# A change to a kernel

A Trainium2 kernel in raw Bass. Each change is traced through the code before it is run; then its result is given, and at the end why.

## The inputs

From the reference program:

~~~python
kernel_name = 'mk_seq_preln_d1_jaxref_r8_3dfc24'
~~~

The reference program's inputs, by name, type and shape:

~~~text
L0_attn_x: float32 [4, 1024, 256]
L0_attn_Wq: float32 [256, 256]
L0_attn_Wk: float32 [256, 256]
L0_attn_Wv: float32 [256, 256]
L0_attn_Wo: float32 [256, 256]
L0_attn_Wb: float32 [256, 16]
L0_ffn_gate_w: float32 [8, 256]
L0_ffn_w_gate: float32 [8, 256, 176]
L0_ffn_w_up: float32 [8, 256, 176]
L0_ffn_w_down: float32 [8, 176, 256]
L0_ffn_sw_gate: float32 [256, 704]
L0_ffn_sw_up: float32 [256, 704]
L0_ffn_sw_down: float32 [704, 256]
L0_ffn_shared_gate_w: float32 [256, 1]
~~~

## The kernel

This version passes the check below. Parts that the changes do not touch are left out, as marked.

~~~python
from contextlib import ExitStack
import concourse.bass as bass
import numpy as np
from concourse import mybir
from concourse.alu_op_type import AluOpType as ALU
F32 = mybir.dt.float32
BF16 = mybir.dt.bfloat16
F32R = mybir.dt.float32r
ACT = mybir.ActivationFunctionType
AX = mybir.AxisListType.X
P = 128
NB, N, D, H, HD = 4, 1024, 256, 16, 16
CT = 32
NC = N // CT
SUB = 16
NQ = N // P
NG = H // 4
E, I, IS = 8, 176, 704
# ... lines 19 to 21 left out
GP = 4
# ... lines 23 to 33 left out
def flat(ap):
    return ap.rearrange("p a b -> p (a b)")
def bc(ap, axis, n):
    shape = list(ap.shape)
    shape.insert(axis, n)
    return ap.unsqueeze(axis).broadcast_to(shape)
def hold(engine, semaphore, value, held):
    engine.wait_ge(semaphore, value)
    engine.sem_inc(held, 1)
def load_constants(nc, m):
# ... lines 44 to 51 left out
    with nc.Block() as block:
        @block.sync
        def _(sp):
            for k in range(4):
                for b in range(NB):
                    sp.dma_start(m.x[32 * b:32 * b + 32, 8 * k:8 * k + 8, :],
                                 m.x_in[b].rearrange("(c i) d -> i c d", i=CT)[:, 8 * k:8 * k + 8, :]) \
                        .then_inc(m.x_loaded[k], 16)
        @block.scalar
        def _(act):
            for dst, src in loads:
                act.dma_start(dst, src).then_inc(m.const_loaded, 16)
            act.wait_ge(m.ln_ready, NC + 2)
            nc.scalar.activation(m.rstd[:], m.rstd[:], ACT.Sqrt).then_inc(m.ln_sqrt, 1)
        @block.vector
        def _(dve):
# ... lines 68 to 83 left out
def projections(nc, m):
    bank = m.bank
    with nc.Block() as block:
        @block.vector
        def _(dve):
            with dve.Fori(0, NC // 2) as cc:
                for u in range(2):
# ... lines 91 to 99 left out
                    for w in range(2):
                        cos = bc(m.cosq[:, bass.ds(c, 1), :].rearrange("p a e -> p (a e)"), 1, 2 * H)
                        sin = bc(m.sinq[:, bass.ds(c, 1), :].rearrange("p a e -> p (a e)"), 1, 2 * H)
                        nc.vector.tensor_tensor(m.rc[:, u, :, w, :], qk[:, :, w, :], cos, ALU.mult).then_inc(m.p_rot, 1)
                        nc.vector.tensor_tensor(m.rs[:, u, :, w, :], qk[:, :, 1 - w, :], sin, ALU.mult).then_inc(m.p_rot, 1)
        @block.gpsimd
        def _(pool):
            with pool.Fori(0, NC // 2) as cc:
                for u in range(2):
                    c = cc * 2 + u
                    pool.wait_ge(m.p_rot, 4 * c + 9)
                    for i in range(2):
                        out = (m.q[:, bass.ds(c, 1), :] if i == 0 else m.kv[:, bass.ds(c, 1), 0, :]) \
                            .rearrange("p a (h w e) -> p (a h) w e", h=H, w=2)
                        hs = slice(H * i, H * i + H)
                        for w, op in ((0, ALU.subtract), (1, ALU.add)):
                            last = nc.gpsimd.tensor_tensor(
                                out[:, :, w, :], m.rc[:, u, hs, w, :], m.rs[:, u, hs, w, :], op)
                    last.then_inc(m.p_rope, 1)
        @block.tensor
        def _(pe):
            with pe.Fori(0, NC // 2) as cc:
                for u in range(2):
                    c = cc * 2 + u
                    pe.wait_ge(m.p_xn, c + 1)
                    pe.wait_ge(m.p_xte, c + 1)
# ... lines 126 to 128 left out
                    last.then_inc(m.p_xt, 1)
                    pe.wait_ge(m.p_xte, c + 2)
                    pe.wait_ge(m.p_rot, 4 * c + 1)
                    pe.wait_ge(m.p_v, c + 1)
# ... lines 133 to 140 left out
        def _(act):
            with act.Fori(0, NC // 2) as cc:
                for u in range(2):
                    c = cc * 2 + u
                    act.wait_ge(m.p_xt, c + 2)
                    nc.scalar.copy(flat(m.xnt[:, u, :, :]), bank(0)[:, 0:D]).then_inc(m.p_xte, 1)
                    act.wait_ge(m.p_qk, c + 1)
                    nc.scalar.copy(m.kv[:, bass.ds(c, 1), 1, :].rearrange("p a d -> p (a d)"), bank(4)[:, 0:D])
                    nc.scalar.copy(m.beta[:, bass.ds(c, 1), :].rearrange("p a h -> p (a h)"),
                                   bank(4)[:, D:D + H]).then_inc(m.p_v, 1)
def normalise_keys(nc, m):
    k_all = m.kv[:, :, 0, :].rearrange("p c (h e) -> p c h e", h=H)
    with nc.Block() as block:
        @block.vector
        def _(dve):
            nc.vector.tensor_scalar(m.q[:, :, :], m.q[:, :, :], HD ** -0.5, None, ALU.mult).then_inc(m.k_q, 1)
            sq = m.sq[:].rearrange("p c (h e) -> p c h e", h=H)
            for j in range(4):
                cs = slice(8 * j, 8 * j + 8)
                nc.vector.tensor_tensor(m.sq[:, cs, :], m.kv[:, cs, 0, :], m.kv[:, cs, 0, :],
                                        ALU.mult).then_inc(m.k_sq, 1)
            for j in range(4):
                cs = slice(8 * j, 8 * j + 8)
                dve.wait_ge(m.k_sq, j + 1)
                nc.vector.tensor_reduce(m.rn[:, cs, :], sq[:, cs], AX, ALU.add).then_inc(m.k_ss, 1)
            dve.wait_ge(m.k_ss, 4)
            nc.vector.tensor_scalar(m.rn[:], m.rn[:], 1e-6, None, ALU.add).then_inc(m.k_ss, 1)
# ... lines 168 to 170 left out
            nc.vector.tensor_scalar(m.beta[:], m.beta[:], 1.0, None, ALU.add).then_inc(m.k_beta, 1)
            dve.wait_ge(m.k_beta, 1)
            nc.vector.reciprocal(m.beta[:], m.beta[:]).then_inc(m.k_beta, 1)
            dve.wait_ge(m.k_beta, 2)
            nc.vector.tensor_scalar(m.beta[:], m.beta[:], 2.0, None, ALU.mult).then_inc(m.k_beta, 1)
            dve.wait_ge(m.k_ss, 6)
            for j in range(4):
                cs = slice(8 * j, 8 * j + 8)
                for c in range(8 * j, 8 * j + 8):
                    last = nc.vector.tensor_tensor(k_all[:, c], k_all[:, c], bc(m.rn[:, c, :], 2, HD), ALU.mult)
                last.then_inc(m.k_norm, 1)
            dve.wait_ge(m.k_beta, 3)
            for s in range(2):
                nc.vector.tensor_scalar(m.beta_half[:, s, :], m.beta[:].rearrange("p c h -> p (c h)"),
                                        m.rowmask[:, s:s + 1], None, ALU.mult).then_inc(m.k_beta, 1)
            nc.vector.transpose(m.beta_lane[:], m.beta[:].rearrange("p c h -> p (c h)")).then_inc(m.k_lane, 1)
            dve.wait_ge(m.k_lane, 1)
            nc.vector.tensor_scalar(m.beta_lane[:], m.beta_lane[:], -1.0, None, ALU.mult).then_inc(m.k_lane, 1)
        @block.scalar
        def _(act):
            act.wait_ge(m.k_ss, 5)
            nc.scalar.activation(m.rn[:], m.rn[:], ACT.Sqrt).then_inc(m.k_sqrt, 1)
            nc.scalar.activation(m.beta[:], m.beta[:], ACT.Exp, scale=-1.0).then_inc(m.k_sqrt, 1)
        @block.gpsimd
        def _(pool):
            pool.wait_ge(m.k_beta, 3)
            for j in range(4):
                pool.wait_ge(m.k_norm, j + 1)
                for c in range(8 * j, 8 * j + 8):
                    last = nc.gpsimd.tensor_tensor(
                        m.sq[:, c, :].rearrange("p (h e) -> p h e", h=H), k_all[:, c],
                        bc(m.beta[:, c, :], 2, HD), ALU.mult)
                last.then_inc(m.k_kb, 1)
        @block.sync
        def _(sp):
            sp.wait_ge(m.k_q, 1)
            sp.dma_start(m.q_dram, m.q[:]).then_inc(m.k_stored, 16)
            for j in range(4):
# ... lines 209 to 426 stand in the diff
                        dve.wait_ge(m.r_vo, 2 * c + s + 1)
                        split = "p (k j e) -> p k j e"
                        nc.vector.tensor_tensor(
# ... lines 430 to 446 stand in the diff
    for k in range(3):
        out = stack[:, :, :, term[k][0], :]
        source = x if k == 0 else rest
        if n:
            hold(pool, done, base + n, held)
        pool.tensor_copy(out, source).then_inc(done, 1)
        n += 1
        hold(pool, done, base + n, held)
        if k < 2:
            pool.tensor_tensor(rest, source, out, ALU.subtract).then_inc(done, 1)
            n += 1
        for t in term[k][1:]:
            pool.tensor_copy(stack[:, :, :, t, :], out).then_inc(done, 1)
# ... lines 460 to 472 left out
def attention(nc, m):
    bank, bank16 = m.bank, m.bank16
    def everywhere(engine, iteration):
        iteration(-1, NG - 2, False, True)
        iteration(-1, NG - 1, True, True)
        with engine.Fori(0, NB - 1) as seq:
            for g in range(NG):
                iteration(seq, g, True, True)
        for g in range(NG):
            iteration(NB - 1, g, g < NG - 1, g < NG - 2)
# ... lines 483 to 488 left out
    sums = flat(m.psum[:, 4:6, :])
    with nc.Block() as block:
        @block.sync
        def _(sp):
            def load(buffers, seq):
                for i in buffers:
                    dst, src = ((m.kn, m.kb_dram), (m.qn, m.q_dram), (m.vn2, m.v_dram))[i]
# ... lines 496 to 499 left out
            def iteration(seq, g, maxima, operands):
# ... lines 501 to 507 left out
                if g == 0:
                    sp.dma_start(m.xres[:], m.x_seq[:, bass.ds(seq * NQ, NQ), :]).then_inc(m.o_x, 16)
# ... lines 510 to 517 left out
                if g == NG - 1 and not (isinstance(seq, int) and seq < 0):
                    for t in range(NQ):
                        sp.wait_ge(m.o_x1, seq * NQ + t + 2)
# ... lines 521 to 529 left out
        def _(pool):
            def iteration(seq, g, maxima, operands):
                unit = seq * NG + g
                if maxima:
# ... lines 534 to 538 left out
                    nc.gpsimd.tensor_copy(
                        m.vg[:, (g + 1) % 2, :, :, 0:HD],
                        m.vn2[:, :, HD * h:HD * h + 64].rearrange("p t (j e) -> p t j e", j=4)).then_inc(m.v_vg, 1)
# ... lines 542 to 557 left out
        def _(pe):
            def iteration(seq, g, maxima, operands):
                unit = seq * NG + g
                now, after, later = 4 * g, 4 * ((g + 1) % NG), 4 * ((g + 2) % NG)
                first = isinstance(seq, int) and seq < 0
# ... lines 563 to 576 left out
                def values(kt, i):
                    piece, pair = divmod(i, 2)
# ... lines 579 to 616 left out
                def fill(n):
# ... lines 618 to 620 left out
                    done = (unit + 2) * NG
# ... lines 622 to 684 left out
        def _(act):
            def iteration(seq, g, maxima, operands):
                unit = seq * NG + g
                first = isinstance(seq, int) and seq < 0
# ... lines 689 to 708 left out
        def _(dve):
# ... lines 710 to 754 left out
            def iteration(seq, g, maxima, operands):
                unit = seq * NG + g
                if maxima:
                    maxima_of(unit + 1)
                if operands:
                    for n in range(NG, FILLS):
                        dve.wait_ge(m.a_t, (unit + 2) * FILLS + n + 1)
                        copy_operand(nc.vector.tensor_copy, m.ks, g, n).then_inc(m.a_ke, 1)
                if not isinstance(seq, int) or seq >= 0:
                    dve.wait_ge(m.v_o, unit * NQ + NQ + 2)
                    nc.vector.tensor_copy(m.ot[:, g, :], sums).then_inc(m.v_read, 1)
                    if g == NG - 1:
                        output(seq)
# ... lines 768 to 772 left out
def second_norm(nc, m):
    bank = m.bank
# ... lines 775 to 791 left out
    parts = [[w[:, i, k, :] for i in range(2)] for w in (m.wg, m.wu_ffn) for k in range(2)]
# ... lines 793 to 800 left out
    with nc.Block() as block:
        @block.sync
        def _(sp):
# ... lines 804 to 819 left out
        def _(act):
# ... lines 821 to 849 left out
        def _(dve):
# ... lines 851 to 883 left out
        def _(pe):
# ... lines 885 to 903 left out
def router(nc, m):
    NT = NB * NQ
    le, ex, gate = m.lg[:, :, 0:E], m.ex[:], m.lg[:, :, E]
    with nc.Block() as block:
        @block.vector
        def _(dve):
# ... lines 910 to 948 left out
        def _(act):
            act.wait_ge(m.t_dve, 2)
            nc.scalar.activation(ex, ex, ACT.Exp).then_inc(m.t_exp, 1)
            nc.scalar.activation(gate, gate, ACT.Exp, scale=-1.0).then_inc(m.t_exp, 1)
        @block.tensor
        def _(pe):
            pe.wait_ge(m.t_dve, 5 + 8 + 5 + 5 + 5)
            for t in range(NT):
                last = nc.tensor.transpose(m.bank16(t // 8)[0:3 * (E + 1), P * (t % 8):P * (t % 8) + P],
                                           m.cparts[:, t].rearrange("p r e -> p (r e)"), m.ident16[:])
                if t % 8 == 7:
                    last.then_inc(m.t_turn, 1)
def experts(nc, m):
    bank = m.bank
# ... lines 963 to 965 left out
    with nc.Block() as block:
        @block.sync
        def _(sp):
# ... lines 969 to 971 left out
            def group(s, u, more):
# ... lines 973 to 978 left out
                sp.dma_start(m.out_seq[:, bass.ds(s * 4, 4), :], m.xg[:, 0]).then_inc(m.e_st, 16)
# ... lines 980 to 988 left out
        def _(pool):
            def split(s, ss, u, first):
                hold(pool, m.e_xt[u], ss * 16 + 16, m.held_pool)
                if not first:
                    hold(pool, m.e_g, s * NI - NI, m.held_pool)
                nc.gpsimd.tensor_copy(m.xtp[:, u, 0], m.xt[:, u]).then_inc(m.e_parts, 1)
                hold(pool, m.e_parts, s * 2 + 1, m.held_pool)
                nc.gpsimd.tensor_tensor(m.xtp[:, u, 1], m.xt[:, u], m.xtp[:, u, 0].bitcast(F32), ALU.subtract) \
                    .then_inc(m.e_parts, 1)
            for u in range(2):
                split(u, 0, u, True)
            with pool.Fori(1, NTG // 2) as ss:
                for u in range(2):
                    split(ss * 2 + u, ss, u, False)
        @block.tensor
        def _(pe):
# ... lines 1005 to 1037 left out
        def _(act):
            with act.Fori(0, NTG) as s:
                for n in range(NI):
                    act.wait_ge(m.e_g, s * NI + n + 1)
                    act.wait_ge(m.e_h, before(s, n) + 1)
                    nc.scalar.activation(m.sg[:, n % 2, :], bank(3 * (n % 2))[:], ACT.Silu).then_inc(m.e_s, 1)
        @block.vector
        def _(dve):
            with dve.Fori(0, NTG) as s:
                for n in range(NI):
                    dve.wait_ge(m.e_s, s * NI + n + 1)
                    nc.vector.tensor_tensor(m.sg[:, n % 2, :], m.sg[:, n % 2, :], bank(3 * (n % 2) + 1)[:],
                                            ALU.mult).then_inc(m.e_t, 1)
                    dve.wait_ge(m.e_t, s * NI + n + 1)
                    nc.vector.tensor_tensor(m.hw[:, n % 2], m.sg[:, n % 2, :], bank(3 * (n % 2) + 2)[:],
                                            ALU.mult).then_inc(m.e_h, 1)
# ... lines 1054 to 1061 left out
                for i in range(2):
                    x = flat(m.xg[:, 0, 2 * i:2 * i + 2, :])
                    nc.vector.tensor_tensor(x, bank(6 + i)[:], x, ALU.add).then_inc(m.e_y, 1)
def layer(nc, ins, consts, out):
# ... lines 1066 to 1073 left out
        return nc.dram_tensor(name, shape, dt, kind="Internal").ap()
    m.q_dram = dram("q_dram", [P, NC, D])
    m.kb_dram = dram("kb_dram", [P, NC, D])
    m.v_dram = dram("v_dram", [P, NC, D])
    m.x1_dram = dram("x1_dram", [P, NB * NQ, D])
    m.xt_dram = dram("xt_dram", [P, NTG, 2, TG])
    m.max_dram = dram("max_dram", [12, N], BF16)
    with ExitStack() as whole:
        def sems(names):
            return [whole.enter_context(nc.semaphore(name)) for name in names.split()]
        m.const_loaded, m.const_done, m.ln_ready, m.ln_sqrt, m.ln_done, m.bn_done = sems("const_loaded const_done ln_ready ln_sqrt ln_done bn_done")
        m.p_xn, m.p_xt, m.p_xte, m.p_qk, m.p_rot, m.p_rope, m.p_v = sems("p_xn p_xt p_xte p_qk p_rot p_rope p_v")
# ... lines 1086 to 1092 stand in the diff
        m.a_ke, = sems("a_ke")
        m.m_max, m.m_s, m.m_part, m.m_t, m.m_rows, m.m_out, m.m_in = sems("m_max m_s m_part m_t m_rows m_out m_in")
        m.v_read, m.v_vg, m.v_exp, m.v_s, m.v_o = sems("v_read v_vg v_exp v_s v_o")
        m.o_x, m.o_x1, m.o_st, m.o_n, m.o_t, m.o_te, m.o_tt = sems("o_x o_x1 o_st o_n o_t o_te o_tt")
        m.o_mm, m.o_bn = sems("o_mm o_bn")
        m.f_gate, m.f_pad, m.f_const, m.f_xn, m.f_ln, m.f_sqrt = sems("f_gate f_pad f_const f_xn f_ln f_sqrt")
        m.f_t, m.f_lg, m.f_lge, m.f_te, m.f_high, m.f_low = sems("f_t f_lg f_lge f_te f_high f_low")
        m.t_dve, m.t_exp, m.t_turn, m.t_out = sems("t_dve t_exp t_turn t_out")
        m.e_st, m.e_x, m.e_y, m.e_h, m.e_g, m.e_d, m.e_t = sems("e_st e_x e_y e_h e_g e_d e_t")
# ... lines 1102 to 1110 stand in the diff
        m.f_x = sems("f_x0 f_x1")
        m.f_xs = sems("f_xs0 f_xs1")
        m.f_w = sems("f_w0 f_w1")
        m.e_xt = sems("e_xt0 e_xt1")
        m.psum = whole.enter_context(nc.psum_tensor("psum", [P, 8, 512], F32))[:]
        m.bank = lambda i: m.psum[:, i, :]
        m.bank16 = lambda i: m.psum[:, i, :].bitcast(BF16)
        def sb(stack, name, shape, dt=F32):
            return stack.enter_context(nc.sbuf_tensor(name, shape, dt))[:]
        m.ident = sb(whole, "ident", [P, P])
        m.ident16 = sb(whole, "ident16", [P, P], BF16)
        m.mv = sb(whole, "mv", [P, NC, 2])
# ... lines 1123 to 1125 left out
        with ExitStack() as first:
            m.q = sb(first, "q", [P, NC, D])
            m.kv = sb(first, "kv", [P, NC, 2, D])
            m.beta = sb(first, "beta", [P, NC, H])
            m.beta_half = sb(first, "beta_half", [P, 2, NC * H])
            m.beta_lane = sb(first, "beta_lane", [P, NC // 2, 2 * H])
            m.rowmask = sb(first, "rowmask", [P, 2])
            m.pairmask = sb(first, "pairmask", [P, 34])
            with ExitStack() as stack:
                m.x = sb(stack, "x", [P, NC, D])
                m.cosq = sb(stack, "cosq", [P, NC, 8])
                m.sinq = sb(stack, "sinq", [P, NC, 8])
                m.w_in = sb(stack, "w_in", [P, 2, 3 * D + H])
                m.stats = sb(stack, "stats", [P, NC, 6])
                m.xn = sb(stack, "xn", [P, 2, D])
                m.xnt = sb(stack, "xnt", [P, 2, 2, P])
                m.rc = sb(stack, "rc", [P, 2, 2 * H, 2, 8])
                m.rs = sb(stack, "rs", [P, 2, 2 * H, 2, 8])
                m.rn = sb(stack, "rn", [P, NC, H])
                m.sq = m.x
                load_constants(nc, m)
# ... lines 1147 to 1177 stand in the diff
            m.vn2 = sb(stack, "vn2", [P, NQ, D])
            m.rest = sb(stack, "rest", [P, NQ, 4, HD])
            m.stage_k = sb(stack, "stage_k", [P, 2, NQ, 4, TERMS, HD], BF16)
            m.stage_q = sb(stack, "stage_q", [P, 2, NQ, 4, TERMS, HD], BF16)
            m.ks = sb(stack, "ks", [P, H, N], BF16)
            m.qs = sb(stack, "qs", [P, H, N], BF16)
            m.wo = sb(stack, "wo", [P, 2, D])
            m.masks = sb(stack, "masks", [P, 2, P])
            m.mask_qk = sb(stack, "mask_qk", [P, P], BF16)
            m.mask_kq = sb(stack, "mask_kq", [P, P], BF16)
            m.nmax = sb(stack, "nmax", [P, 2, NQ, 4])
            m.mparts = sb(stack, "mparts", [P, NQ, 3, 4], BF16)
            m.mrows = sb(stack, "mrows", [12, N], BF16)
            m.rsum = sb(stack, "rsum", [P, 2, H])
# ... lines 1192 to 1198 left out
        with ExitStack() as stack:
# ... lines 1200 to 1203 left out
            m.ct = sb(stack, "ct", [3 * (E + 1), NB * N], BF16)
            m.xg = sb(stack, "xg", [P, 2, 4, D])
            with ExitStack() as inner:
# ... lines 1207 to 1228 left out
def constants():
# ... lines 1230 to 1233 left out
    pair = np.zeros((P, 34), np.float32)
# ... lines 1235 to 1270 left out
~~~

## The check

Each version is built for the chip and then run in the instruction-level simulator with its race detector on. The run must end, and the outputs must be finite and agree with the reference within bounds. A version can fail by a data race, a semaphore race, a deadlock, NaN or inf, wrong values, a read of memory that it has not written, or a refusal by the build. The simulator fills memory that was never written with NaN and refuses most reads of bytes that still belong to an earlier tile.

## Change 1, to the kernel above

~~~diff
--- before.py
+++ after.py
@@ -209,218 +209,250 @@
                 sp.wait_ge(m.k_kb, j + 1)
                 sp.dma_start(m.kb_dram[:, 8 * j:8 * j + 8, :], m.sq[:, 8 * j:8 * j + 8, :]).then_inc(m.k_stored, 16)
             sp.wait_ge(m.k_stored, 16 * 5)
-def triangular_inverses(nc, m):
+PT = 2 * GP
+ROW_STEPS = 4
+WHOLE_ROWS = 8
+SLOTS = GP + WHOLE_ROWS + 2 * (SUB - 1 - WHOLE_ROWS) + 2
+def delta_rule(nc, m):
     bank = m.bank
-    solve_steps = 2 + 4 * (SUB - 1)
+    def everywhere(engine, iteration, prelude):
+        iteration(-2, False, False, True)
+        iteration(-1, False, True, True)
+        prelude()
+        with engine.Fori(0, NC // PT - 2) as p:
+            iteration(p, True, True, True)
+        iteration(NC // PT - 2, True, True, False)
+        iteration(NC // PT - 1, True, False, False)
+    def nothing():
+        pass
     with nc.Block() as block:
         @block.gpsimd
         def _(pool):
-            with pool.Fori(0, NC // 2 // GP) as gg:
-                for i in range(2 * GP):
-                    c = gg * (2 * GP) + i
-                    hold(pool, m.g_kt, c + 1, m.held_pool)
-                    nc.gpsimd.tensor_copy(m.kc[:], m.kv[:, bass.ds(c, 1), 0, :].rearrange("p a d -> p (a d)")) \
-                        .then_inc(m.g_kc, 1)
-                hold(pool, m.x_back, gg * GP + GP + 1, m.held_pool)
-                nc.gpsimd.tensor_copy(m.xt[:, bass.ds(gg * GP, GP), :], m.xb[:]).then_inc(m.x_copy, 1)
+            def keys(c):
+                hold(pool, m.g_kt, c + 1, m.held_pool)
+                nc.gpsimd.tensor_copy(m.kc[:], m.kv[:, bass.ds(c, 1), 0, :].rearrange("p a d -> p (a d)")) \
+                    .then_inc(m.g_kc, 1)
+            def steps(p, i, recur, gram, more):
+                c = p * PT + i
+                if recur:
+                    for s in range(2):
+                        pool.wait_ge(m.r_ds, 2 * c + s + 1)
+                        nc.gpsimd.tensor_tensor(
+                            m.kb[:, s].rearrange("p (h e) -> p h e", h=H),
+                            m.kv[:, bass.ds(c, 1), 0, :].rearrange("p a (h e) -> p (a h) e", h=H),
+                            bc(m.beta_half[:, s, bass.ds(c * H, H)], 2, HD), ALU.mult).then_inc(m.r_kb, 1)
+                if gram:
+                    keys(c + 2 * PT)
+                if recur:
+                    if more:
+                        hold(pool, m.r_wu_mm, c + 1, m.held_pool)
+                        fetch(p, i + 2)
+                    for s in range(2):
+                        hold(pool, m.r_vn, 2 * c + s + 1, m.held_pool)
+                        if s == 0:
+                            hold(pool, m.r_v, c + 1, m.held_pool)
+                        nc.gpsimd.tensor_tensor(m.vt[:, s], m.vn[:, s], m.rowmask[:, s:s + 1].broadcast_to([P, D]),
+                                                ALU.mult).then_inc(m.r_vo, 1)
+                    hold(pool, m.r_vo, 2 * c + 4, m.held_pool)
+                    nc.gpsimd.tensor_tensor(m.v[:, bass.ds(c, 1), :].rearrange("p a d -> p (a d)"), m.vt[:, 0],
+                                            m.vt[:, 1], ALU.add).then_inc(m.r_v, 1)
+            def fetch(p, i):
+                c, u, g = p * PT + i, i % 2, i % PT // 2
+                if g == 0:
+                    hold(pool, m.x_back, p * GP + (i // PT) * GP + GP, m.held_pool)
+                x_t = m.xb[:, g].rearrange("p (i u h) -> p u h i", i=32, u=2)
+                nc.gpsimd.tensor_copy(m.xc[:, u], x_t[:, u]).then_inc(m.r_xc, 1)
+                nc.gpsimd.tensor_copy(m.kvc[:, u], m.kv[:, bass.ds(c, 1), :, :].rearrange("p a w d -> p (a w) d")) \
+                    .then_inc(m.r_xc, 1)
+            def iteration(p, recur, solve, gram):
+                for i in range(PT):
+                    steps(p, i, recur, gram, solve or i < PT - 2)
+            def prelude():
+                fetch(0, 0)
+                fetch(0, 1)
+            everywhere(pool, iteration, prelude)
         @block.tensor
         def _(pe):
-            with pe.Fori(0, NC) as c:
+            def turn_keys(c):
                 pe.wait_ge(m.g_kc, c + 1)
                 pe.wait_ge(m.g_kt1, c + 1)
                 for k in range(2):
-                    last = nc.tensor.transpose(bank(0)[:, k * P:(k + 1) * P], m.kc[:, k * P:(k + 1) * P], m.ident[:])
+                    last = nc.tensor.transpose(bank(4)[:, (2 + k) * P:(3 + k) * P], m.kc[:, k * P:(k + 1) * P],
+                                               m.ident[:])
                 last.then_inc(m.g_kt, 1)
+            def gram_matrices(c):
                 pe.wait_ge(m.g_kt2, 2 * c + 2)
                 hold(pe, m.g_out, 2 * c + 1, m.held)
                 for k in range(2):
                     for b in range(NB):
                         for j in range(4):
                             r = slice(32 * j, 32 * j + 32)
-                            out = bank(4 + j)[32 * b:32 * b + 32, 64 * k:64 * k + 64].rearrange("p (s t) -> p s t", s=2)
+                            f = slice(P + 64 * k, P + 64 * k + 64)
+                            out = bank(4 + j)[32 * b:32 * b + 32, f].rearrange("p (s t) -> p s t", s=2)
                             last = nc.tensor.matmul(out, m.kt1[r, k, 32 * b:32 * b + 32],
                                                     m.kt2[r, :, k, 32 * b:32 * b + 32], start=True, stop=True)
                 last.then_inc(m.g_mm, 1)
+            def heads_wu(u, hs):
+                for h in hs:
+                    for b in range(NB):
+                        r = slice(32 * b, 32 * b + 32)
+                        last = nc.tensor.matmul(bank(b)[r, 32 * h:32 * h + 32].rearrange("p (w e) -> p w e", w=2),
+                                                m.xc[r, u, h, :], m.kvc[r, u, :, HD * h:HD * h + HD],
+                                                start=True, stop=True)
+                return last
+            def transpose_w(c, u):
+                pe.wait_ge(m.r_wu, 4 * c + 4)
+                for k in range(2):
+                    last = nc.tensor.transpose(bank(0)[:, k * P:(k + 1) * P], m.wu[:, u, 0, k * P:(k + 1) * P],
+                                               m.ident[:])
+                last.then_inc(m.r_wt_mm, 1)
+            def steps(p, i, gram, more):
+                c, u = p * PT + i, i % 2
+                pe.wait_ge(m.r_wt, c + 1)
+                parts = [range(0, 6), range(6, 11), range(11, 16)]
+                for s in range(2):
+                    hold(pe, m.r_s, 2 * c + s + 1, m.held)
+                    for b in range(NB):
+                        for k in range(2):
+                            for j in range(4):
+                                r = slice(32 * j, 32 * j + 32)
+                                last = nc.tensor.matmul(bank(4 + j)[32 * b:32 * b + 32, 32 * k:32 * k + 32],
+                                                        m.wt[r, u, k, 32 * b:32 * b + 32], m.s[r, b, k, :],
+                                                        start=True, stop=True)
+                    last.then_inc(m.r_ws, 1)
+                    if more:
+                        if s == 0:
+                            hold(pe, m.r_xc, 2 * c + 4, m.held)
+                        last = heads_wu(1 - u, parts[2 * s])
+                        if s == 1:
+                            last.then_inc(m.r_wu_mm, 1)
+                    pe.wait_ge(m.r_vn, 2 * c + s + 1)
+                    hold(pe, m.r_kb, 2 * c + s + 1, m.held)
+                    for k in range(2):
+                        for j in range(4):
+                            for b in range(NB):
+                                r = slice(32 * b, 32 * b + 32)
+                                f = slice(k * P + 32 * j, k * P + 32 * j + 32)
+                                last = nc.tensor.matmul(bank(4 + b)[32 * j:32 * j + 32, 64 + 32 * k:96 + 32 * k],
+                                                        m.kb[r, s, f], m.vn[r, s, f], start=True, stop=True)
+                    last.then_inc(m.r_ds, 1)
+                    if s == 0 and gram:
+                        turn_keys(c + 2 * PT)
+                    if s == 0 and more:
+                        heads_wu(1 - u, parts[1])
+                if more:
+                    transpose_w(c + 1, 1 - u)
+                if gram:
+                    gram_matrices(c + 2 * PT)
+            def iteration(p, recur, solve, gram):
+                for i in range(PT):
+                    if recur:
+                        steps(p, i, gram, solve or i < PT - 1)
+                    else:
+                        turn_keys(p * PT + i + 2 * PT)
+                        gram_matrices(p * PT + i + 2 * PT)
+            def prelude():
+                pe.wait_ge(m.r_xc, 2)
+                heads_wu(0, range(H)).then_inc(m.r_wu_mm, 1)
+                transpose_w(0, 0)
+            everywhere(pe, iteration, prelude)
         @block.scalar
         def _(act):
-            with act.Fori(0, NC // 2) as g:
-                for u in range(2):
-                    c = g * 2 + u
-                    act.wait_ge(m.g_kt, c + 2)
-                    act.wait_ge(m.g_mm, c + 1)
-                    nc.scalar.copy(flat(m.kt1[:]), bank(0)[:, 0:D]).then_inc(m.g_kt1, 1)
-                    act.wait_ge(m.g_kt1, c + 2)
-                    for s in range(2):
-                        nc.scalar.activation(flat(m.kt2[:, s, :, :]), flat(m.kt1[:]), ACT.Copy,
-                                             scale=m.pairmask[:, 32 + s:33 + s]).then_inc(m.g_kt2, 1)
-                    act.wait_ge(m.g_mm, c + 2)
-                    if u == 0:
-                        act.wait_ge(m.g_tr, g + 1)
-                    for k in range(2):
-                        src = m.psum[:, 4:8, 64 * k:64 * k + 64].rearrange("p j (s t) -> p j s t", s=2)
-                        dst = m.gs[:].rearrange("p (t u k j s) -> p u k j s t", t=32, u=2, k=2, j=4)[:, u, k]
-                        nc.scalar.copy(dst, src).then_inc(m.g_out, 1)
-        @block.vector
-        def _(dve):
-            xl = m.xl[:].rearrange("p g (i k) -> p g i k", i=32)
-            gram = m.gram[:].rearrange("p (j i) -> p i j", j=32)
-            with dve.Fori(0, NC // 2 // GP) as gg:
-                n = 0
-                base = gg * solve_steps
-                dve.wait_ge(m.x_back, gg * GP + 1)
-                nc.vector.memset(m.xl[:], 0.0).then_inc(m.solve, 1)
-                n += 1
-                dve.wait_ge(m.solve, base + n)
-                nc.vector.memset(m.xl[:, :, 0:1024:33], 1.0).then_inc(m.solve, 1)
-                n += 1
-                for g in range(GP):
-                    dve.wait_ge(m.g_out, gg * (4 * GP) + g * 4 + 5)
-                    dve.wait_ge(m.g_an, gg * (2 * GP) + 2 * g + 1)
-                    nc.vector.transpose(m.gram[:], m.gs[:]).then_inc(m.g_tr, 1)
-                    dve.wait_ge(m.g_tr, gg * GP + g + 2)
-                    beta = m.beta_lane[:, bass.ds(gg * GP + g, 1), :].rearrange("p a j -> p (a j)")
-                    for s in range(2):
-                        r = slice(SUB * s, SUB * s + SUB)
-                        nc.vector.tensor_tensor(m.an[:, s, g], gram[:, r, r], bc(beta[:, r], 1, SUB),
-                                                ALU.mult).then_inc(m.g_an, 1)
-                dve.wait_ge(m.g_an, gg * (2 * GP) + 2 * GP + 1)
-                for i in range(1, SUB):
-                    for s in range(2):
-                        dve.wait_ge(m.solve, base + n - s)
-                        r = slice(SUB * s, SUB * s + i)
-                        nc.vector.tensor_tensor(m.prod[:, s, :, 0:i, 0:i], bc(m.an[:, s, :, i, 0:i], 2, i),
-                                                xl[:, :, r, r].rearrange("p g j k -> p g k j"),
-                                                ALU.mult).then_inc(m.solve, 1)
-                        n += 1
-                    for s in range(2):
-                        dve.wait_ge(m.solve, base + n - 1)
-                        nc.vector.tensor_reduce(xl[:, :, SUB * s + i, SUB * s:SUB * s + i],
-                                                m.prod[:, s, :, 0:i, 0:i], AX, ALU.add).then_inc(m.solve, 1)
-                        n += 1
-                assert n == solve_steps
-                dve.wait_ge(m.solve, base + n)
-                dve.wait_ge(m.x_copy, gg + 1)
-                for g in range(GP):
-                    nc.vector.transpose(m.xb[:, g, :], m.xl[:, g, :]).then_inc(m.x_back, 1)
-def recurrence(nc, m):
-    bank = m.bank
-    def heads_wu(pe, u, hs):
-        for h in hs:
-            for b in range(NB):
-                r = slice(32 * b, 32 * b + 32)
-                last = nc.tensor.matmul(bank(b)[r, 32 * h:32 * h + 32].rearrange("p (w e) -> p w e", w=2),
-                                        m.xc[r, u, h, :], m.kvc[r, u, :, HD * h:HD * h + HD],
-                                        start=True, stop=True)
-        return last
-    def transpose_w(pe, c, u):
-        pe.wait_ge(m.r_wu, 4 * c + 4)
-        for k in range(2):
-            last = nc.tensor.transpose(bank(0)[:, k * P:(k + 1) * P], m.wu[:, u, 0, k * P:(k + 1) * P], m.ident[:])
-        last.then_inc(m.r_wt_mm, 1)
-    def steps(pe, c, u, more):
-        pe.wait_ge(m.r_wt, c + 1)
-        if more:
-            pe.wait_ge(m.r_xc, 2 * c + 4)
-        parts = [range(0, 6), range(6, 11), range(11, 16)]
-        for s in range(2):
-            hold(pe, m.r_s, 2 * c + s + 1, m.held)
-            for b in range(NB):
+            def keys(c):
+                act.wait_ge(m.g_kt, c + 2)
+                act.wait_ge(m.g_mm, c + 1)
+                nc.scalar.copy(flat(m.kt1[:]), bank(4)[:, 2 * P:4 * P]).then_inc(m.g_kt1, 1)
+                act.wait_ge(m.g_kt1, c + 2)
+                for s in range(2):
+                    nc.scalar.activation(flat(m.kt2[:, s, :, :]), flat(m.kt1[:]), ACT.Copy,
+                                         scale=m.pairmask[:, 32 + s:33 + s]).then_inc(m.g_kt2, 1)
+            def gram_out(i):
                 for k in range(2):
-                    for j in range(4):
-                        r = slice(32 * j, 32 * j + 32)
-                        last = nc.tensor.matmul(bank(4 + j)[32 * b:32 * b + 32, 32 * k:32 * k + 32],
-                                                m.wt[r, u, k, 32 * b:32 * b + 32], m.s[r, b, k, :],
-                                                start=True, stop=True)
-            last.then_inc(m.r_ws, 1)
-            if more:
-                last = heads_wu(pe, 1 - u, parts[2 * s])
-                if s == 1:
-                    last.then_inc(m.r_wu_mm, 1)
-            pe.wait_ge(m.r_vn, 2 * c + s + 1)
-            hold(pe, m.r_kb, 2 * c + s + 1, m.held)
-            for k in range(2):
-                for j in range(4):
-                    for b in range(NB):
-                        r = slice(32 * b, 32 * b + 32)
-                        f = slice(k * P + 32 * j, k * P + 32 * j + 32)
-                        last = nc.tensor.matmul(bank(4 + b)[32 * j:32 * j + 32, 64 + 32 * k:96 + 32 * k],
-                                                m.kb[r, s, f], m.vn[r, s, f], start=True, stop=True)
-            last.then_inc(m.r_ds, 1)
-            if more and s == 0:
-                heads_wu(pe, 1 - u, parts[1])
-        if more:
-            transpose_w(pe, c + 1, 1 - u)
-    with nc.Block() as block:
-        @block.gpsimd
-        def _(pool):
-            def fetch(g, u):
-                x_t = m.xt[:, bass.ds(g, 1), :].rearrange("p a (i u h) -> p a u h i", i=32, u=2)
-                nc.gpsimd.tensor_copy(m.xc[:, u], x_t[:, 0, u]).then_inc(m.r_xc, 1)
-            def body(g, u, more):
-                c = g * 2 + u
-                for s in range(2):
-                    pool.wait_ge(m.r_ds, 2 * c + s + 1)
-                    nc.gpsimd.tensor_tensor(
-                        m.kb[:, s].rearrange("p (h e) -> p h e", h=H),
-                        m.kv[:, bass.ds(c, 1), 0, :].rearrange("p a (h e) -> p (a h) e", h=H),
-                        bc(m.beta_half[:, s, bass.ds(c * H, H)], 2, HD), ALU.mult).then_inc(m.r_kb, 1)
-                if more:
-                    pool.wait_ge(m.r_wu_mm, c + 1)
-                    fetch(g + 1, u)
-                    nc.gpsimd.tensor_copy(m.kvc[:, u], m.kv[:, bass.ds(c + 2, 1), :, :].rearrange("p a w d -> p (a w) d")) \
-                        .then_inc(m.r_xc, 1)
-                for s in range(2):
-                    hold(pool, m.r_vn, 2 * c + s + 1, m.held_pool)
-                    if s == 0:
-                        hold(pool, m.r_v, c + 1, m.held_pool)
-                    nc.gpsimd.tensor_tensor(m.vt[:, s], m.vn[:, s], m.rowmask[:, s:s + 1].broadcast_to([P, D]),
-                                            ALU.mult).then_inc(m.r_vo, 1)
-                hold(pool, m.r_vo, 2 * c + 4, m.held_pool)
-                nc.gpsimd.tensor_tensor(m.v[:, bass.ds(c, 1), :].rearrange("p a d -> p (a d)"), m.vt[:, 0], m.vt[:, 1],
-                                        ALU.add).then_inc(m.r_v, 1)
-            for u in range(2):
-                fetch(0, u)
-                nc.gpsimd.tensor_copy(m.kvc[:, u], m.kv[:, u]).then_inc(m.r_xc, 1)
-            with pool.Fori(0, NC // 2 - 1) as g:
-                for u in range(2):
-                    body(g, u, True)
-            for u in range(2):
-                body(NC // 2 - 1, u, False)
-        @block.tensor
-        def _(pe):
-            pe.wait_ge(m.r_xc, 2)
-            heads_wu(pe, 0, range(H)).then_inc(m.r_wu_mm, 1)
-            transpose_w(pe, 0, 0)
-            with pe.Fori(0, NC // 2 - 1) as g:
-                for u in range(2):
-                    steps(pe, g * 2 + u, u, True)
-            for u in range(2):
-                steps(pe, NC - 2 + u, u, u == 0)
-        @block.scalar
-        def _(act):
-            def body(c, u, first=False):
+                    src = m.psum[:, 4:8, P + 64 * k:P + 64 * k + 64].rearrange("p j (s t) -> p j s t", s=2)
+                    dst = m.gs[:, i // 2].rearrange("p (t u k j s) -> p u k j s t", t=32, u=2, k=2, j=4)[:, i % 2, k]
+                    nc.scalar.copy(dst, src).then_inc(m.g_out, 1)
+            def w_and_u(c, u):
                 act.wait_ge(m.r_wu_mm, c + 1)
-                if not first:
-                    act.wait_ge(m.r_vn, 2 * c - 2)
                 for b in range(NB):
                     r = slice(32 * b, 32 * b + 32)
                     nc.scalar.copy(m.wu[r, u].rearrange("p w (h e) -> p w h e", h=H),
                                    bank(b)[r, :].rearrange("p (h w e) -> p w h e", h=H, w=2)).then_inc(m.r_wu, 1)
                 act.wait_ge(m.r_wt_mm, c + 1)
-                if not first:
-                    act.wait_ge(m.r_ws, 2 * c - 2)
                 nc.scalar.copy(flat(m.wt[:, u]), bank(0)[:, 0:D]).then_inc(m.r_wt, 1)
-            body(0, 0, True)
-            body(1, 1)
-            with act.Fori(1, NC // 2) as g:
-                for u in range(2):
-                    body(g * 2 + u, u)
+            def iteration(p, recur, solve, gram):
+                for i in range(PT):
+                    c = p * PT + i
+                    if gram:
+                        keys(c + 2 * PT)
+                    if recur and (solve or i < PT - 1):
+                        w_and_u(c + 1, 1 - i % 2)
+                    if gram:
+                        act.wait_ge(m.g_mm, c + 2 * PT + 2)
+                        if i % 2 == 0 and not (isinstance(p, int) and p == -2):
+                            act.wait_ge(m.g_tr, (p + 1) * GP + i // 2 + 1)
+                        gram_out(i)
+            def prelude():
+                w_and_u(0, 0)
+            everywhere(act, iteration, prelude)
         @block.vector
         def _(dve):
-            nc.vector.memset(m.s[:], 0.0).then_inc(m.r_s, 1)
-            with dve.Fori(0, NC // 2) as g:
-                for u in range(2):
-                    c = g * 2 + u
+            xl = m.xl[:].rearrange("p g (i k) -> p g i k", i=32)
+            gram_t = m.gram[:].rearrange("p (j i) -> p i j", j=32)
+            def systems(p, g):
+                pair = p * GP + g
+                dve.wait_ge(m.g_out, 4 * pair + 5)
+                dve.wait_ge(m.g_an, 2 * pair + 1)
+                nc.vector.transpose(m.gram[:], m.gs[:, g]).then_inc(m.g_tr, 1)
+                dve.wait_ge(m.g_tr, pair + 1)
+                beta = m.beta_lane[:, bass.ds(pair, 1), :].rearrange("p a j -> p (a j)")
+                for s in range(2):
+                    r = slice(SUB * s, SUB * s + SUB)
+                    nc.vector.tensor_tensor(m.an[:, s, g], gram_t[:, r, r], bc(beta[:, r], 1, SUB),
+                                            ALU.mult).then_inc(m.g_an, 1)
+            def products(p, i):
+                done = p * (ROW_STEPS * (SUB - 1)) + ROW_STEPS * (i - 1)
+                if i == 1:
+                    dve.wait_ge(m.g_an, (p + 1) * (2 * GP) + 1)
+                for s in range(2):
+                    if i > 1:
+                        dve.wait_ge(m.solve, done - 1 + s)
+                    r = slice(SUB * s, SUB * s + i)
+                    nc.vector.tensor_tensor(m.prod[:, s, :, 0:i, 0:i], bc(m.an[:, s, :, i, 0:i], 2, i),
+                                            xl[:, :, r, r].rearrange("p g j k -> p g k j"),
+                                            ALU.mult).then_inc(m.solve, 1)
+            def sums(p, i):
+                done = p * (ROW_STEPS * (SUB - 1)) + ROW_STEPS * (i - 1)
+                for s in range(2):
+                    dve.wait_ge(m.solve, done + 1 + s)
+                    nc.vector.tensor_reduce(xl[:, :, SUB * s + i, SUB * s:SUB * s + i],
+                                            m.prod[:, s, :, 0:i, 0:i], AX, ALU.add).then_inc(m.solve, 1)
+            def back(p, half):
+                if half == 0:
+                    dve.wait_ge(m.solve, (p + 1) * (ROW_STEPS * (SUB - 1)))
+                    if not isinstance(p, int) or p > 0:
+                        dve.wait_ge(m.r_xc, p * (2 * PT))
+                for g in range(half * GP // 2, (half + 1) * GP // 2):
+                    nc.vector.transpose(m.xb[:, g, :], m.xl[:, g, :]).then_inc(m.x_back, 1)
+                if half == 1:
+                    dve.wait_ge(m.x_back, (p + 1) * GP)
+            def solve_slot(p, n):
+                if n < GP:
+                    systems(p, n)
+                elif n < GP + WHOLE_ROWS:
+                    products(p, n - GP + 1)
+                    sums(p, n - GP + 1)
+                elif n < SLOTS - 2:
+                    i, part = divmod(n - GP - WHOLE_ROWS, 2)
+                    (products, sums)[part](p, WHOLE_ROWS + 1 + i)
+                elif n < SLOTS:
+                    back(p, n - (SLOTS - 2))
+            def iteration(p, recur, solve, gram):
+                if not recur:
+                    for n in range(SLOTS if solve else 0):
+                        solve_slot(p + 1, n)
+                    return
+                for i in range(PT):
+                    c, u = p * PT + i, i % 2
                     dve.wait_ge(m.r_wu, 4 * c + 4)
                     for s in range(2):
                         dve.wait_ge(m.r_ws, 2 * c + s + 1)
@@ -430,17 +462,28 @@
                             m.vn[:, s].rearrange(split, k=2, j=4), m.wu[:, u, 1].rearrange(split, k=2, j=4),
                             m.psum[:, 4:8, 0:64].rearrange("p j (k e) -> p k j e", k=2),
                             ALU.subtract).then_inc(m.r_vn, 1)
+                        if solve:
+                            solve_slot(p + 1, 4 * i + 2 * s)
                         dve.wait_ge(m.r_ds, 2 * c + s + 3)
                         nc.vector.tensor_tensor(
                             m.ds[:], m.psum[:, 4:8, 64:128].rearrange("p b (k e) -> p b k e", k=2),
                             bc(bc(m.pairmask[:, 0:32], 1, 2), 1, NB), ALU.mult).then_inc(m.r_dsm, 1)
                         dve.wait_ge(m.r_dsm, 2 * c + s + 1)
                         nc.vector.tensor_tensor(m.s[:], m.s[:], m.ds[:], ALU.add).then_inc(m.r_s, 1)
+                        if solve:
+                            solve_slot(p + 1, 4 * i + 2 * s + 1)
+            nc.vector.memset(m.xl[:], 0.0).then_inc(m.x_clear, 1)
+            dve.wait_ge(m.x_clear, 1)
+            nc.vector.memset(m.xl[:, :, 0:1024:33], 1.0).then_inc(m.x_clear, 1)
+            nc.vector.memset(m.s[:], 0.0).then_inc(m.r_s, 1)
+            dve.wait_ge(m.x_clear, 2)
+            everywhere(dve, iteration, nothing)
         @block.sync
         def _(sp):
-            sp.wait_ge(m.r_v, NC + 1)
-            sp.dma_start(m.v_dram, m.v[:]).then_inc(m.r_stored, 16)
-            sp.wait_ge(m.r_stored, 16)
+            for p in range(NC // PT):
+                sp.wait_ge(m.r_v, PT * (p + 1) + 1)
+                sp.dma_start(m.v_dram[:, PT * p:PT * p + PT, :], m.v[:, PT * p:PT * p + PT, :]).then_inc(m.r_stored, 16)
+            sp.wait_ge(m.r_stored, 16 * (NC // PT))
 def split_and_stack(pool, held, stack, x, rest, parts, done, base):
     term = [[t for t in range(TERMS) if parts[t] == k] for k in range(3)]
     n = 0
@@ -1086,7 +1129,7 @@
         m.k_q, m.k_sq, m.k_ss, m.k_sqrt, m.k_beta, m.k_lane, m.k_norm = sems("k_q k_sq k_ss k_sqrt k_beta k_lane k_norm")
         m.k_kb, m.k_stored = sems("k_kb k_stored")
         m.g_kc, m.g_kt, m.g_kt1, m.g_kt2, m.g_mm, m.g_out, m.g_tr = sems("g_kc g_kt g_kt1 g_kt2 g_mm g_out g_tr")
-        m.solve, m.x_back, m.x_copy, m.g_an, m.held, m.held_sp, m.held_pool = sems("solve x_back x_copy g_an held held_sp held_pool")
+        m.solve, m.x_back, m.x_clear, m.g_an, m.held, m.held_sp, m.held_pool = sems("solve x_back x_clear g_an held held_sp held_pool")
         m.r_xc, m.r_wu_mm, m.r_wu, m.r_wt_mm, m.r_wt, m.r_kb, m.r_ws = sems("r_xc r_wu_mm r_wu r_wt_mm r_wt r_kb r_ws")
         m.r_vn, m.r_ds, m.r_dsm, m.r_s, m.r_vo, m.r_v, m.r_stored = sems("r_vn r_ds r_dsm r_s r_vo r_v r_stored")
         m.a_const, m.a_masks, m.a_vg, m.a_k, m.a_q, m.a_t, m.a_qe = sems("a_const a_masks a_vg a_k a_q a_t a_qe")
@@ -1102,9 +1145,8 @@
         m.e_s, m.e_parts, m.e_high, m.e_low = sems("e_s e_parts e_high e_low")
         m.starts = [
             (m.e_d, 1), (m.e_h, 1), (m.e_st, 1), (m.e_y, 1), (m.g_an, 1), (m.g_kt, 1), (m.g_kt1, 1), (m.g_mm, 1), (m.g_out, 1),
-            (m.g_tr, 1), (m.o_x1, 1), (m.p_rope, 2), (m.p_rot, 5), (m.p_v, 1), (m.p_xt, 1), (m.p_xte, 1),
-            (m.r_ds, 2), (m.r_v, 1), (m.r_vo, 2), (m.v_exp, 2), (m.v_o, 2), (m.v_read, 1), (m.x_back, 1),
-            (m.x_copy, 1),
+            (m.o_x1, 1), (m.p_rope, 2), (m.p_rot, 5), (m.p_v, 1), (m.p_xt, 1), (m.p_xte, 1),
+            (m.r_ds, 2), (m.r_v, 1), (m.r_vo, 2), (m.v_exp, 2), (m.v_o, 2), (m.v_read, 1),
         ]
         m.x_loaded = sems("x_loaded0 x_loaded1 x_loaded2 x_loaded3")
         m.a_loaded = sems("a_loaded0 a_loaded1 a_loaded2")
@@ -1147,31 +1189,26 @@
                 projections(nc, m)
                 normalise_keys(nc, m)
             with ExitStack() as stack:
-                m.xt = sb(stack, "xt", [P, NC // 2, 1024])
-                with ExitStack() as inner:
-                    m.an = sb(inner, "an", [P, 2, GP, SUB, SUB])
-                    m.prod = sb(inner, "prod", [P, 2, GP, SUB - 1, SUB - 1])
-                    m.gs = sb(inner, "gs", [P, 1024])
-                    m.gram = sb(inner, "gram", [P, 1024])
-                    m.kc = sb(inner, "kc", [P, D])
-                    m.kt1 = sb(inner, "kt1", [P, 2, P])
-                    m.kt2 = sb(inner, "kt2", [P, 2, 2, P])
-                    scratch = m.q.rearrange("p c d -> p (c d)")
-                    m.xl, m.xb = (scratch[:, i * GP * 1024:(i + 1) * GP * 1024].rearrange("p (g f) -> p g f", g=GP)
-                                  for i in range(2))
-                    triangular_inverses(nc, m)
-                with ExitStack() as inner:
-                    m.xc = sb(inner, "xc", [P, 2, H, CT])
-                    m.kvc = sb(inner, "kvc", [P, 2, 2, D])
-                    m.wu = sb(inner, "wu", [P, 2, 2, D])
-                    m.wt = sb(inner, "wt", [P, 2, 2, P])
-                    m.kb = sb(inner, "kb", [P, 2, D])
-                    m.vn = sb(inner, "vn", [P, 2, D])
-                    m.vt = sb(inner, "vt", [P, 2, D])
-                    m.s = sb(inner, "s", [P, NB, 2, 32])
-                    m.ds = sb(inner, "ds", [P, NB, 2, 32])
-                    m.v = m.q
-                    recurrence(nc, m)
+                m.xl = sb(stack, "xl", [P, GP, 1024])
+                m.xb = sb(stack, "xb", [P, GP, 1024])
+                m.an = sb(stack, "an", [P, 2, GP, SUB, SUB])
+                m.prod = sb(stack, "prod", [P, 2, GP, SUB - 1, SUB - 1])
+                m.gs = sb(stack, "gs", [P, GP, 1024])
+                m.gram = sb(stack, "gram", [P, 1024])
+                m.kc = sb(stack, "kc", [P, D])
+                m.kt1 = sb(stack, "kt1", [P, 2, P])
+                m.kt2 = sb(stack, "kt2", [P, 2, 2, P])
+                m.xc = sb(stack, "xc", [P, 2, H, CT])
+                m.kvc = sb(stack, "kvc", [P, 2, 2, D])
+                m.wu = sb(stack, "wu", [P, 2, 2, D])
+                m.wt = sb(stack, "wt", [P, 2, 2, P])
+                m.kb = sb(stack, "kb", [P, 2, D])
+                m.vn = sb(stack, "vn", [P, 2, D])
+                m.vt = sb(stack, "vt", [P, 2, D])
+                m.s = sb(stack, "s", [P, NB, 2, 32])
+                m.ds = sb(stack, "ds", [P, NB, 2, 32])
+                m.v = m.q
+                delta_rule(nc, m)
         with ExitStack() as stack:
             m.kn = sb(stack, "kn", [P, NQ, D])
             m.qn = sb(stack, "qn", [P, NQ, D])
~~~

### Trace

1. Hunks in order. (a) `triangular_inverses` and `recurrence` merge into `delta_rule`; `everywhere` skews three stages (gram p+2, solve p+1, recurrence p) over periods of PT=8 chunks. Gram moves to banks 4-7 columns 128..255, key transposes to bank 4 columns 256..511; `gs` gets GP=4 slots; `xt` and `x_copy` go; `xb` feeds `xc` directly. (b) The vector loop calls `solve_slot` twice per sub-step; `m.v` is stored in four DMAs. (c) `x_copy` becomes `x_clear`. (d) `starts` loses g_tr, x_back, x_copy. (e) Allocations: all buffers live together; `xl`, `xb` are no longer in `q`.

2. Slot counts. SLOTS = 4+8+2·7+2 = 28. The recurrence offers 4·8 = 32 slots, n = 4i+2s and 4i+2s+1, so 0..31 covers 28. Rows 1..8 are whole; n=12..25 gives i=0..6, rows 9..15; n=26, 27 are `back` halves 0 and 1. All 15 rows appear once, and `solve` rises 4·15 = 60 per period, which matches ROW_STEPS·(SUB-1).

3. Solve waits. Row i has done = 60p+4(i-1). Products s=0 waits done-1, products s=1 waits done. After row i-1 the order is prod0, prod1, red0, red1, so done-1 covers red0 and done covers red1. Sums s wait done+1+s, the matching product. At i=1 of period p≥1, products write `prod` and read `xl` column 0, the diagonal, with only the g_an wait. The last reduce of the former period, which read `prod`, was covered by `back`'s wait for 60(p+1) on the same engine. At i=1, `xl[:, :, r, r]` is a diagonal 1, which solving never rewrites; the lower triangle is rewritten row by row. Row i reads only rows below i, already new in this period. The stale remainder is overwritten before use.

4. Does `xl` get rewritten while `back` reads it? `back` half 1 waits x_back ≥ (p+1)·GP, so all four transposes are complete first. x_back starts at 0 now, consistent with its removal from `starts`.

5. `xb` reuse. `back(p,0)` with p≥1 waits r_xc ≥ 16p. Each fetch adds 2, so chunks 0..8p-1 fetched gives 16p. In recurrence iteration p-1, the fetch for chunk i+2 happens in steps i, so chunk 8p-1 is fetched at i=5. `back(p,·)` runs at n=26: i=6, s=1, first slot. Fetch of chunk 8p-1 needs r_wu_mm ≥ c+1 with c=8(p-1)+5, an earlier step. It closes. The next fetch, i=6 giving i+2=8, g=0: wait x_back ≥ p'·4+(8//8)·4+4 = 4p'+8, the end of `back(p'+1)`, which occurs at vector step i=6 s=1 second slot.

6. Is that a deadlock? Pool step i=6 does: both kb tensors after r_ds s=0 and s=1, keys, then wait r_wu_mm c+1, then fetch(p,8) waiting for x_back, then vn multiply. Vector at i=6: s=1 does vn, slot n=26, wait r_ds for s=1, ds, s, slot n=27 with `back` half 1. What does vector need before that? r_ds from tensor, which needs r_kb (2c+s+1) from the pool. `hold(pe, r_kb, 2c+s+1)`: pool issues kb s after `r_ds ≥ 2c+s+1`; r_ds starts at 2, so kb(c,0) needs the count of 2c-1 subchunks, kb(c,1) needs 2c. Thus kb s=1 does not wait for the current s=1. Vector s=1 needs r_ws, from r_s, neither of which needs pool's fetch(p,8). Does `vn` overwrite wait on pool vt? The left-out lines before the subtract include `dve.wait_ge(m.r_vo, 2 * c + s + 1)` with r_vo starting at 2: at (c,1) it needs 2c+2, i.e. 2c pool increments, all from the previous chunks. Pool's vt for c=6 is after the fetch, so this is satisfied without it. No cycle at i=6. At i=7, vector s=0 needs r_vo 2c+1, i.e. 2c-1 increments, c-1's s=0, following the fetch, which x_back has released by then.

7. Tensor at i=6, s=0: heads_wu(1-u) for chunk 7 waits r_xc ≥ 2c+4, chunk c+1 fetched, done at step i=5. Turn_keys waits g_kc ≥ c+16+1 and `g_kt1 ≥ c'+1`. Pool keys(c+16) comes after both kb and holds g_kt ≥ c'+1 (start 1, i.e. c' transposes complete). Pool kb s=1 needs r_ds ≥ 2c+2, which is subchunk (c,-) count 2c: subchunks through c-1 only. Tensor posts those earlier. So keys are ready before r_ds(c,0) matters; no cycle.

8. Scalar order per step: keys(c'), w_and_u(c+1), then g_mm wait, gram_out. Keys wait g_kt c'+2, from tensor's s=0 phase. `w_and_u(c+1)` waits r_wu_mm c+2, from s=1, then r_wt_mm. Tensor transpose_w waits r_wu 4(c+1)+4, four copies of chunk c+1. Tensor then gram_matrices waits g_kt2 ≥ 2c'+2, already issued by scalar keys, and g_out ≥ 2c'+1. gram_out waits g_mm. Consistent. The g_tr wait, at i even: for gram period p+2 it requires (p+1)·4+i/2+1 transposes, that is, gs slot i/2 of period p+1 consumed. Vector's systems for p+1 are at slots 0..3, i=0 s=0 to s=1. At scalar i=0 needs slot n=0, i=2 needs n=1. In time.

9. Does the vector at n=0 need the gram of period p+1 complete? `g_out ≥ 4·pair+5`, start 1, so 4(pair+1) copies, produced an iteration before. g_an wait 2·pair+1, start 1, ensures earlier gram consumers are done. `an` slot g is rewritten after the last period's products; `back` ordered them. In iteration -1, vector runs all slots for period 0 while gram period 1 runs; g_tr waits there ask (−1+1)·4+i/2+1. Close. `back(0)` has p=int 0 and skips r_xc.

10. Indices at p=-1: solve_slot(0, n), keys(c+16) = 8..15; at p=-2, 0..7. In the Fori p 0..1 gives gram 16..31. Iteration 2: recur and solve of 3. Iteration 3: recur only. In the last, tensor more = i<7, pool more = i<6, scalar i<7. Counts match: fetches to chunk 31, heads to 31. `gs` at scalar i=0, p=-1: g_tr ≥ 1.

11. Fetch g==0 inside steps: `i % PT // 2` gives 0 for i = 8 and 9, and both wait. fetch(0,0) in the prelude waits x_back ≥ 4. `p*PT+i` for i=8 is the next period's chunk 0. Bounds hold.

12. Dropped waits: the old scalar body waited r_vn ≥ 2c-2 and r_ws ≥ 2c-2 before overwriting wu[u] and wt[u]. Now w_and_u(c+1) writes wu[1-u], last read by vn(c-1,1). It waits r_wu_mm ≥ c+2, whose matmul is issued after `r_s` hold 2c+2. r_s start is the memset's 1, so that means the s-update of (c,0) is done, after vn(c,0) and vn(c-1,1). Is the chain carried by increments? r_s(c,0) follows dve r_ds wait, and r_ds(c,0) follows tensor's wait for r_vn ≥ 2c+1, which counts vn(c-1,1). It is transitive. wt[1-u] was read by tensor W·S of c-1, with r_ws; vn waited on it. r_wt_mm is later. Closed likewise.

13. PSUM banks. Tensor writes bank 4-7 for ds, turn_keys and gram, while vector or scalar reads the same bank × quadrant; the Trainium skill's PSUM page says two engines on one bank and quadrant at once raise a collision, even at disjoint columns. Trace tensor in s=0: W·S, r_ws; vector reads columns 0..63; tensor waits r_vn, then ds matmuls to 64..127, r_ds. Then the vector reads 64..127 of banks 4-7 for `ds`. Immediately afterwards, with `gram`, tensor issues `turn_keys` transposes into bank 4 columns 256..511, all quadrants. Its waits are g_kc ≥ c'+1 and g_kt1 ≥ c'+1, neither of which follows the vector's ds read.

14. Question: does any line order turn_keys after r_dsm(c,0)? g_kc comes from pool keys, after kb(c,1), which waits r_ds ≥ 2c+2, the end of (c-1,1)'s matmuls. g_kt1 is scalar's copy of the previous chunk. Neither depends on vector's `m.ds` read of (c,0). So transposes into bank 4 run while vector reads `m.psum[:, 4:8, 64:128]`. Vector's read needs `r_ds ≥ 2c+3`, signalled just before the transposes. The overlap is direct: the two start together.

15. Second such place: scalar `keys` copies bank 4 columns 256..511 after g_kt while vector still reads bank 4 for ds(c,0), and while tensor proceeds to W·S(c,1), held only on r_s 2c+2, writing banks 4-7 columns 0..63. Nothing makes tensor wait for g_kt1(c') before these. Third: after `r_ds(c,1)` tensor does transpose_w and gram_matrices into banks 4-7 columns 128..255 while vector reads ds(c,1); gram waits g_kt2 and g_out only. Then gram_out by scalar reads banks 4-7 while W·S of c+1 may write after r_wt and r_s only.

16. Does the check count such an overlap? Bytes are disjoint in each case, so a race detector keyed on bytes would pass it. The old code offers evidence: in the old recurrence, `heads_wu` wrote banks 0-3 and vector read banks 4-7, and tensor's accesses to 4-7 were fenced by r_vn and r_s. In the old inverses, banks 0 and 4-7 were separated too: gram matmuls in bank 4-7 waited g_out, keys waited g_mm. In old `heads_wu` with bank 0 transposes, tensor's chunk c+1 heads for bank 0 wait r_wt first. The earlier projections show bank(4) with both v and beta, one engine. So every printed earlier use kept one engine per bank at a time; the passing code gives no sign that same-bank overlap is tolerated, and the stated check names a PSUM bank conflict among data races.

17. Space. Per partition: q 32 KiB, kv 64, beta 2, beta_half 4, beta_lane 2; xl 16, xb 16, an 8, prod 2·4·225·4 = 7200 B, gs 16, gram 4, kc 1, kt1 1, kt2 2, xc 4, kvc 4, wu 4, wt 2, kb, vn, vt 2 each, s 1, ds 1. Sum 104 + 86 + 7 = about 197 KiB, plus ident 0.5, ident16 0.25, mv 0.25 and masks: about 198 KiB against 208; some lines are unseen. It fits on the printed lines.

18. `m.v = m.q`: q was stored to DRAM before this block by k_stored; v is written by pool here, and the per-period store waits r_v ≥ 8(p+1)+1 with start 1. Good.

19. Weighing. Semaphore counts, skew and reuse all close. What remains is the shared banks 4-7: the tensor engine's transposes and gram matmuls meet the vector's ds read of the same bank and quadrants with no wait between. It is met first in the loop's first step, c=0. The forecast is a data race as a PSUM bank conflict; the doubt is whether the detector counts disjoint columns of one bank.

Verdict before the run: it fails with a data race (chance of passing: 42 in 100).

### Result

The version failed with a data race.

~~~text
PsumBankConflict: PSUM bank conflict (core 0): Activation READ(psum) and the earlier PE WRITE(psum) both use PSUM bank 4, partitions 0-31, and nothing orders them: the earlier instruction is PE instruction #228 and engine Activation is only synchronized with PE instructions through #226.
Prior Instruction I-1578 :  PE Matmult out=[dt.float32@psum_set+2432:[[4096, 128], [1, 128]]] in=[dt.float32@ident_set:[[128, 128], [1, 128]], dt.float32@kc_set+128:[[256, 128], [1, 128]]] start_tensor_calc=True stop_tensor_calc=True is_transpose=True tile_size=(128, 128) tile_position=(0, 0)  update:S[g_kt]++1
Current Instruction I-7659 : ACT TensorCopy wait:S[g_mm]>=2 out=[dt.float32@gs_set:[[4096, 128], [1, 8], [32, 32]]] in=[dt.float32@psum_set+2176:[[4096, 128], [512, 4], [1, 64]]]  update:S[g_out]++1
~~~

## Trying a fix

Steps 13 to 16 found the fault class, but not this pair. The prior Matmult at psum+2432 is the second transpose of `turn_keys`, bank 4 column 384; the current ACT copy at psum+2176 is `gram_out`, bank 4 column 128. Its `g_mm>=2` covers chunk 0's gram matmuls, PE #226; the pair ending at #228 fits chunk 1's transposes, which wait only for `g_kc` and `g_kt1`. The change moved the transposes from bank 0 into bank 4. The detector goes by bank and partitions, so every handoff of banks 4-7 needs a wait: ACT's gram read before the next PE write, the `ds` read before `turn_keys` and before `gram_matrices`, the key copy before W·S(c,1). A wait behind `gram_matrices` serves both the next `turn_keys` and the next W·S, including the first step without gram.

~~~diff
--- before.py
+++ after.py
@@ -293,4 +293,5 @@
                                                     m.kt2[r, :, k, 32 * b:32 * b + 32], start=True, stop=True)
                 last.then_inc(m.g_mm, 1)
+                hold(pe, m.g_out, 2 * c + 3, m.held)
             def heads_wu(u, hs):
                 for h in hs:
@@ -338,10 +339,14 @@
                     last.then_inc(m.r_ds, 1)
                     if s == 0 and gram:
+                        hold(pe, m.r_dsm, 2 * c + 1, m.held)
                         turn_keys(c + 2 * PT)
                     if s == 0 and more:
                         heads_wu(1 - u, parts[1])
+                    if s == 0 and gram:
+                        hold(pe, m.g_kt1, c + 2 * PT + 2, m.held)
                 if more:
                     transpose_w(c + 1, 1 - u)
                 if gram:
+                    hold(pe, m.r_dsm, 2 * c + 2, m.held)
                     gram_matrices(c + 2 * PT)
             def iteration(p, recur, solve, gram):
~~~

`g_out` starts at 1 and gains 2 per chunk, so 2c+3 means both gram copies are done; `g_kt1` starts at 1, `r_dsm` likely at 0. The new risk is a deadlock: `gram_out` may wait for `g_tr`, but slots 0 to 3 all fall in the vector's first step, which needs nothing the tensor engine withholds. No space is added. The doubt is a second fault behind this one, in the skewed stages or in a left-out line. Chance of passing: 82 in 100.

The patched version passed the check.

The run confirms that the four added holds are enough for the check and that no deadlock follows. It does not prove each hold alone, nor was the patched version run on a chip. The patch cures the fault and keeps the layout. It gives up overlaps: the tensor engine waits out both gram copies, the key copy and the `ds` reads. The `m.g_out, 2 * c + 1` hold in `gram_matrices` becomes redundant.

## Why change 1 failed

The rule that decides the case is the one that the message applies: two engines that use one PSUM bank and the same partitions need an order, however far apart their columns lie. In the passing kernel the same waits sufficed: the key transposes used `bank(0)` and the gram matmuls banks 4 to 7, so the `g_out` hold inside `gram_matrices` had to keep only the next gram matmuls behind the gram copies.

A run on the chip could go wrong: the Trainium skill's PSUM page measures a TensorE write against a ScalarE read on one bank and quadrant as PSUM_COLLISION, with wrong reads, even at disjoint columns. This kernel's collision there is not run.

The trace in hindsight. The forecast was right. Steps 13 to 16 reached the rule, one bank shared at disjoint columns, but on other pairs, chiefly the vector's `ds` read. The reported pair was missed; step 8 checked those waits without banks.

Step 19's "met first in the loop's first step, c=0" holds for its vector pair only: the reported fault falls earlier, in iteration -2, before any recurrence. Step 16, "the stated check names a PSUM bank conflict among data races", is false: the check names only a data race. Step 6, "left-out lines before the subtract include", is false: the `r_vo` wait is printed. Step 15 lists "transpose_w and gram_matrices into banks 4-7"; `transpose_w` writes bank 0.

The result settles the doubt about disjoint columns. The vector pair was never reported by a run; the patched version orders it through the two `r_dsm` holds.

To carry over. When a change puts two stages' PSUM outputs into one bank at different columns, check for each access, read or write, that it is ordered against every other engine's access to that bank and quadrant, starting with the prologue iterations.
